# A change to a kernel

A Trainium2 kernel in raw Bass. Each change is traced through the code before it is run; then its result is given, and at the end why.

## The inputs

The reference program's inputs, by name, type and shape:

~~~text
x: float32 [256, 512]
src: int32 [4096]
dst: int32 [4096]
edge_weight: float32 [4096]
L0_gnn_weight: float32 [512, 512]
L0_gnn_bias: float32 [512]
L0_mix_Wq: float32 [512, 512]
L0_mix_bq: float32 [512]
L0_mix_Wk: float32 [512, 512]
L0_mix_bk: float32 [512]
L0_mix_Wv: float32 [512, 512]
L0_mix_bv: float32 [512]
L0_mix_Wp: float32 [512, 512]
L0_mix_bp: float32 [512]
L0_ffn_r_w1: float32 [512, 128]
L0_ffn_r_b1: float32 [128]
L0_ffn_r_w2: float32 [128, 3]
L0_ffn_r_b2: float32 [3]
L0_ffn_wq0: float32 [512, 512]
L0_ffn_wk0: float32 [512, 512]
L0_ffn_wv0: float32 [512, 512]
L0_ffn_wo0: float32 [512, 512]
L0_ffn_wq1: float32 [512, 512]
L0_ffn_wk1: float32 [512, 256]
L0_ffn_wv1: float32 [512, 256]
L0_ffn_wo1: float32 [512, 512]
L0_ffn_wq2: float32 [512, 512]
L0_ffn_wk2: float32 [512, 64]
L0_ffn_wv2: float32 [512, 64]
L0_ffn_wo2: float32 [512, 512]
L1_gnn_Wm: float32 [512, 256]
L1_gnn_bm: float32 [256]
L1_gnn_W1: float32 [512, 128]
L1_gnn_b1: float32 [128]
L1_gnn_gamma: float32 [128]
L1_gnn_beta: float32 [128]
L1_gnn_W2: float32 [128, 512]
L1_gnn_b2: float32 [512]
L1_mix_Wq: float32 [512, 512]
L1_mix_Wk: float32 [512, 512]
L1_mix_Wv: float32 [512, 512]
L1_mix_Wo: float32 [512, 512]
L1_mix_omega_q: float32 [64, 64]
L1_mix_omega_k: float32 [64, 64]
L1_ffn_router_w1: float32 [128, 512]
L1_ffn_router_b1: float32 [128]
L1_ffn_router_w2: float32 [8, 128]
L1_ffn_router_b2: float32 [8]
L1_ffn_norm_s_w: float32 [512]
L1_ffn_norm_s_b: float32 [512]
L1_ffn_norm_t_w: float32 [512]
L1_ffn_norm_t_b: float32 [512]
L1_ffn_sp_in_w: float32 [4, 1536, 512]
L1_ffn_sp_in_b: float32 [4, 1536]
L1_ffn_sp_out_w: float32 [4, 512, 512]
L1_ffn_sp_out_b: float32 [4, 512]
L1_ffn_tq_w: float32 [4, 512, 512]
L1_ffn_tq_b: float32 [4, 512]
L1_ffn_tk_w: float32 [4, 512, 512]
L1_ffn_tk_b: float32 [4, 512]
L1_ffn_tv_w: float32 [4, 512, 512]
L1_ffn_tv_b: float32 [4, 512]
L1_ffn_tp_w: float32 [4, 512, 512]
L1_ffn_tp_b: float32 [4, 512]
L1_ffn_cross_in_w: float32 [1536, 512]
L1_ffn_cross_in_b: float32 [1536]
L1_ffn_cross_out_w: float32 [512, 512]
L1_ffn_cross_out_b: float32 [512]
L1_ffn_norm_mlp_w: float32 [512]
L1_ffn_norm_mlp_b: float32 [512]
L1_ffn_mlp_w1: float32 [2048, 512]
L1_ffn_mlp_b1: float32 [2048]
L1_ffn_mlp_w2: float32 [512, 2048]
L1_ffn_mlp_b2: float32 [512]
~~~

## The kernel

This version passes the check below. Parts that the changes do not touch are left out, as marked.

~~~python
from contextlib import ExitStack
import numpy as np
import concourse.bass as bass
from concourse import mybir
ALU = mybir.AluOpType
ACT = mybir.ActivationFunctionType
AX = mybir.AxisListType
F32 = mybir.dt.float32
BF16 = mybir.dt.bfloat16
I32 = mybir.dt.int32
F32R = mybir.dt.float32r
P = 128
N = 256
D = 512
H = 8
NT = N // P
DC = D // P
HP = H // 2
# ... lines 19 to 21 left out
EG = 4
GROUPS = EC // EG
DEFERRED = 5
PLAIN_ORDER = [6, 7, 5]
# ... lines 26 to 28 left out
K0, K1 = 3, 4
SMALLEST = 2.0 ** -120
EPS = 1e-5
SCALE = 0.125
MASKED = -1e30
RAW = 19
# ... lines 35 to 113 left out
    return first, width, holds
RING_AT, RING_WIDTH, RING_HOLDS = ring()
def loads_until(n):
    return sum(RING_HOLDS[m] is not None for m in range(n % RAW, n + 1, RAW))
# ... lines 118 to 123 stand in the diff
LN_IN0, LN_FFN, LN_IN1, LN_GRAPH, LN_X3, LN_Z, LN_MLP = range(7)
def build(nc, x, edges, gate, cols, rows, router_rows, routers, omegas, weights, ffn_w, sp_w, tm_w,
          sp_cols, tm_cols, sp_row, tm_row, out):
    with ExitStack() as ctx:
        def sb(name, shape, dt=F32):
            return ctx.enter_context(nc.sbuf_tensor(name, shape, dt))
        def sem(name):
            return ctx.enter_context(nc.semaphore(name))
        wraw = sb("wraw", [P, RAW, D])
        wh = sb("wh", [P, SPLIT, DC, D], F32R)
        wl = sb("wl", [P, SPLIT, DC, D], F32R)
        rslot = sb("rslot", [P, ROWS, D])
        X = sb("X", [P, NT, D])
        XN = sb("XN", [P, NT, D])
        ZN = sb("ZN", [P, NT, D])
# ... lines 139 to 147 left out
        K = sb("K", [P, DC, N])
        V = sb("V", [P, NT, HP, P + 1])
# ... lines 150 to 160 left out
        big2 = sb("big2", [P, 1024])
# ... lines 162 to 164 left out
        ident = sb("ident", [P, P])
# ... lines 166 to 177 left out
        dst16 = sb("dst16", [P, 2, EG, N], BF16)
        edge_f = sb("edge_f", [P, 2, EC])
        ew = sb("ew", [P, 4, EC])
        ew16 = sb("ew16", [P, 2, EC], BF16)
        ewr = sb("ewr", [P, 2, EC], F32R)
        gmax = sb("gmax", [P, 4])
# ... lines 184 to 190 stand in the diff
        rowsum = sb("rowsum", [P, NT])
        rsum = sb("rsum", [P, NT])
        valid = sb("valid", [P, NT])
        nmax = sb("nmax", [P, H, NT])
        psum_ = sb("psum_", [P, H, NT])
        rprob = sb("rprob", [P, NT, H])
        den = sb("den", [P, NT, H])
        pool_t = sb("pool_t", [P, NT, DC])
        pool_c = sb("pool_c", [P, DC])
        hid_c = sb("hid_c", [P, 1])
        r = sb("r", [1, 64])
        ridx = sb("ridx", [1, 4], I32)
        hotlo5 = big2[:, 512:1024].bitcast(BF16).rearrange("p (c n) -> p c n", c=EG)
        hot6, hot7 = [b[:, :, :].rearrange("p a n -> p (a n)").bitcast(BF16).rearrange("p (c k n) -> p c k n", c=EG, k=4)
                      for b in (PR, PT)]
        hotlo6, hotlo7 = [b[:, :, :].rearrange("p t n -> p (t n)").bitcast(BF16).rearrange("p (c n) -> p c n", c=EG)
                          for b in (attT, att)]
        cnt, adj = XN[:, 0, :].rearrange("p (t n) -> p t n", t=NT), XN[:, 1, :].rearrange("p (t n) -> p t n", t=NT)
        hg = ZN
# ... lines 210 to 228 left out
        raw_loaded = [sem(f"raw_loaded{i}") for i in range(RAW)]
        high_done = sem("high_done")
        low_done = [sem("low_by_pool"), sem("low_by_vector")]
        high_taken = sem("high_taken")
        full_form = sem("full_form")
        split_high = sem("split_high")
        split_low = sem("split_low")
        q_high, q_low, k_high = sem("q_high"), sem("q_low"), sem("k_high")
        row_loaded = [sem(f"row_loaded{i}") for i in range(ROWS)]
        full = [sem(f"bank_full{i}") for i in range(ROTATING)]
        read = [sem(f"bank_read{i}") for i in range(ROTATING)]
        acc_full, acc_read = sem("acc_full"), sem("acc_read")
        x_loaded = [sem(f"x_loaded{t}") for t in range(NT)]
        edges_loaded, params_loaded = sem("edges_loaded"), sem("params_loaded")
        scol_loaded, tcol_loaded = sem("scol_loaded"), sem("tcol_loaded")
        consts = sem("consts")
        gate_max, gate_neg, gate_exp = sem("gate_max"), sem("gate_neg"), sem("gate_exp")
        hots_src, hots_src_by_vector = sem("hots_src"), sem("hots_src_by_vector")
        hots_dst, hots_weighted = sem("hots_dst"), sem("hots_weighted")
        weight_parts = sem("weight_parts")
        hots_plain, hots_scaled = sem("hots_plain"), sem("hots_scaled")
        hots_used, sums_full = sem("hots_used"), sem("sums_full")
# ... lines 251 to 257 stand in the diff
        phi_in, phi_exp, phi_ready = sem("phi_in"), sem("phi_exp"), sem("phi_ready")
        score_max, sums_inverted = sem("score_max"), sem("sums_inverted")
        heads_high = sem("heads_high")
        heads_low = [sem("heads_low_by_vector"), sem("heads_low_by_pool")]
        logit_max, logit_exp, route_ready = sem("logit_max"), sem("logit_exp"), sem("route_ready")
        out_ready, out_stored = sem("out_ready"), sem("out_stored")
        dve_step = sem("dve_step")
        def bank(job):
            return banks[TURN[job][1]]
        def filled(eng, job):
            eng.wait_ge(full[TURN[job][1]], TURN[job][0] + 1)
        def stored(eng, job):
            eng.wait_ge(read[TURN[job][1]], TURN[job][0] + 1)
        def full_of(job):
            return full[TURN[job][1]]
# ... lines 273 to 276 left out
        def low_ready(eng, k):
            if k in LOW_ON_VECTOR:
                eng.wait_ge(low_done[1], LOW_ON_VECTOR.index(k) + 1)
            else:
                eng.wait_ge(low_done[0], LOW_ON_POOL.index(k) + 1)
        def raw(k, choice=None):
            at = RING_AT[k] % RAW
            if RING_WIDTH[k] == 1:
                return wraw[:, at, :]
            return wraw[:, bass.ds(choice + at, 1), :].rearrange("p a n -> p (a n)")
# ... lines 287 to 304 left out
        def column(name, i=0):
            return col[:, COLS[name][0] + i:COLS[name][0] + i + 1]
        def by_pair(ap):
            return ap.rearrange("p (h n) -> p h n", h=HP)
        def token(t):
            return slice(t * P, (t + 1) * P)
        def by_pairs(tile, j):
            return tile[:, 2 * j:2 * j + 2, :].rearrange("p c n -> p (c n)")
        def lows_there(eng, name, j):
            if name in LOWS_BY_VECTOR:
# ... lines 315 to 322 stand in the diff
            for t in range(NT):
                sp.dma_start(X[:, t, :], x[t * P:(t + 1) * P, :]).then_inc(x_loaded[t], 16)
            index = {}
            def load_row(name):
# ... lines 327 to 337 left out
            def load_quarter(w, c, choice=0):
# ... lines 339 to 359 left out
            for w in WEIGHTS:
# ... lines 361 to 380 left out
                if w == "mix_v":
                    sp.dma_start(col[:, :], cols).then_inc(params_loaded, 16)
                if w == "mix_p":
                    sp.dma_start(router_w[:, :, :], routers).then_inc(params_loaded, 16)
                    sp.dma_start(rrow[:, :], router_rows).then_inc(params_loaded, 16)
                    sp.wait_ge(consts, ALL_CONSTS)
                    for i in range(2):
                        for b in range(2):
                            sp.dma_start(omega[64 * b:64 * b + 64, i, 64 * b:64 * b + 64], omegas[i, :, :])\
                              .then_inc(params_loaded, 16)
            for t in range(NT):
                sp.wait_ge(out_ready, t + 1)
                sp.dma_start(out[t * P:(t + 1) * P, :], ZN[:, t, :]).then_inc(out_stored, 16)
            sp.wait_ge(out_stored, 16 * NT)
        @block.tensor
        def _(pe):
            mm, transpose = nc.tensor.matmul, nc.tensor.transpose
            def take(job):
                turn, b = TURN[job]
                if turn:
                    pe.wait_ge(read[b], turn)
                return banks[b]
            def keep_warm(n, ps=acc[0]):
                for _ in range(n):
                    mm(ps[:, 0:P], ident[:, :], ident[:, :], start=True, stop=True)
# ... lines 406 to 414 left out
            def with_low(ps, w, src, t):
                for c in range(DC):
                    last = mm(ps[:, :], src[1][:, c, token(t)], parts(quarter(w, c))[0], start=False, stop=c == DC - 1)
                last.then_inc(full_of(f"{w}.{t}"), 1)
# ... lines 419 to 434 left out
            def turn_tile(prefix, src, n, t):
                pe.wait_ge(ln_out, 2 * n + t + 1)
                ps = take(f"{prefix}.{t}")
                for c in range(DC):
                    last = transpose(ps[:, token(c)], src[:, t, token(c)], ident[:, :])
                last.then_inc(full_of(f"{prefix}.{t}"), 1)
            def to_features(prefix, src, n):
                for t in range(NT):
                    turn_tile(prefix, src, n, t)
# ... lines 444 to 452 left out
            def both_tiles(w, src):
                pss = [take(f"{w}.{t}") for t in range(NT)]
                for c in range(DC + LAG):
# ... lines 456 to 466 left out
                    for t in range(NT):
                        mm(pss[t][:, :], src[0][:, b, token(t)], low, start=False, stop=False)
                        last = mm(pss[t][:, :], src[1][:, b, token(t)], high, start=False, stop=b == DC - 1)
                        if b == DC - 1:
                            last.then_inc(full_of(f"{w}.{t}"), 1)
            def routed_halves(w, src, high, low):
                pss = [take(f"{w}.{j}") for j in range(2)]
                def passes(c, w_part, x_part, begin=False, end=False):
                    for j in range(2):
# ... lines 476 to 479 left out
                        if end:
                            last.then_inc(full_of(f"{w}.{j}"), 1)
# ... lines 482 to 509 left out
            def per_feature(w, src, j, job=None, heads=None):
# ... lines 511 to 516 left out
                features_with_low(ps, w, src, j, range(DC)).then_inc(full_of(job or f"{w}.{j % 2}"), 1)
            def fresh_features(w, jobs, src, high, low):
# ... lines 519 to 528 left out
                for j in range(2):
                    features_with_low(pss[j], w, src, j, (2, 3)).then_inc(full_of(jobs[j]), 1)
            def turn_chunks(prefix, pss, src, n, t):
                pe.wait_ge(ln_out, 2 * n + t + 1)
                for j in range(2):
                    for f in range(2):
                        at = f * N + t * P
                        last = transpose(pss[j][:, at:at + P], src[:, t, token(2 * j + f)], ident[:, :])
                    if t == NT - 1:
                        last.then_inc(full_of(f"{prefix}.{j}"), 1)
# ... lines 539 to 545 left out
            def edge_group(g):
                if g in SOURCES_BY_VECTOR:
                    pe.wait_ge(hots_src_by_vector, SOURCES_BY_VECTOR.index(g) + 1)
                else:
                    pe.wait_ge(hots_src, EG * (g + 1))
                pe.wait_ge(hots_weighted, g + 1)
                h, _ = hots(g)
                for c in range(EG):
                    for t in range(NT):
                        last = mm(acc[t][:, :], h[:, c, 0, token(t)], h[:, c, 2:4, :], start=g == c == 0, stop=False,
                                  skip_group_check=True)
                last.then_inc(hots_used, 1)
            def late_counts():
                ps = take("cnt.late")
                for g in PLAIN_ORDER:
                    pe.wait_ge(hots_plain, PLAIN_ORDER.index(g) + 1)
                    h, _ = hots(g)
                    for c in range(EG):
                        for t in range(NT):
                            last = mm(ps[:, t * N:(t + 1) * N], h[:, c, 0, token(t)], h[:, c, 1, :],
# ... lines 566 to 576 stand in the diff
                if end:
                    last.then_inc(sums_full, 1)
            def linear_sums(name, kphi, first):
                pe.wait_ge(phi_ready, first + 2)
                for i in range(2):
                    ps = take(f"{name}.kv.{i}")
                    for p in range(2):
                        for t in range(NT):
                            last = mm(ps[:, p * (P + 1):(p + 1) * (P + 1)], kphi[:, t, token(2 * i + p)],
                                      V[:, t, 2 * i + p, :], start=t == 0, stop=t == NT - 1)
                    last.then_inc(full_of(f"{name}.kv.{i}"), 1)
            def linear_products(name, qphi, first):
# ... lines 589 to 591 left out
                for n in range(2 * NT):
# ... lines 593 to 598 left out
                    last.then_inc(full_of(f"{name}.num.{n}"), 1)
            def turn_heads(name, t):
# ... lines 601 to 605 left out
                last.then_inc(full_of(f"{name}.oT.{t}"), 1)
# ... lines 607 to 609 left out
            def router_hidden(n):
                pe.wait_ge(params_loaded, 16 * 7)
                if n == 0:
                    pe.wait_ge(pool_read, 3)
                else:
                    stored(pe, "r1.sum")
                ps = take(f"r{n}.hid")
                for c in range(DC):
                    last = mm(ps[:, 0:1], router_w[:, n, token(c)], pool_c[:, c:c + 1], start=c == 0, stop=c == DC - 1)
                last.then_inc(full_of(f"r{n}.hid"), 1)
            def router_logits(n):
                stored(pe, f"r{n}.hid")
                ps = take(f"r{n}.out")
                a, b = COLS[f"r{n}_w2"]
                mm(ps[0:1, 0:b - a], hid_c[:, :], col[:, a:b], start=True, stop=True)\
                    .then_inc(full_of(f"r{n}.out"), 1)
            def attention(name, behind_scores):
                a, causal = ATTENTIONS.index(name), name == "tm"
                def scores(pair):
# ... lines 629 to 639 left out
                    if not causal:
                        for t in range(NT):
                            at, last_tile = slice(t * N, (t + 1) * N), t == NT - 1
                            for q, k in ((0, 0), (0, 1), (1, 0)):
                                for i in range(2):
                                    last = mm(pss[i][:, at], halves_of(QR[q], token(t))[i],
                                              halves_of(KR[k], slice(None))[i], start=t == q == k == 0, stop=q == 1,
                                              skip_group_check=True)
                                    if last_tile and q == 1:
                                        last.then_inc(full_of(f"{name}.s{pair[i]}"), 1)
# ... lines 650 to 654 left out
                    for i in range(2):
# ... lines 656 to 658 left out
                        last.then_inc(full_of(f"{name}.s{pair[i]}"), 1)
                def turn_probs(h):
# ... lines 661 to 664 left out
                    last.then_inc(full_of(f"{name}.t{h}"), 1)
                def values(p):
# ... lines 667 to 671 left out
                    at = p % 2 * N
                    for t in range(NT):
                        skip = P if causal and t == 1 else 0
                        for i, h in enumerate(pair_of(p)):
                            s = slice(64 * i, 64 * i + 64)
                            last = mm(acc[p // 2][s, at + skip:at + N], V[:, t, p, s],
                                      PT[:, h % 4, t * N:(t + 1) * N - skip], start=at == t == 0,
                                      stop=at > 0 and t == NT - 1, skip_group_check=True)
                    if at:
                        last.then_inc(acc_full, 1)
                def spread_sums(j):
                    pe.wait_ge(sums_inverted, 2 * a + j + 1)
                    ps = take(f"{name}.r{j}")
# ... lines 685 to 691 stand in the diff
                        scores(pair_of(p))
                    if p == 1:
                        behind_scores()
                    for job in meanwhile(name, p):
# ... lines 696 to 713 left out
            transpose(take("gateT")[:, 0:P], gmax[:, 0:1].broadcast_to([P, P]), ident[:, :])\
                .then_inc(full_of("gateT"), 1)
# ... lines 716 to 743 left out
            def turn_table(job, table):
                ps = take(job)
                for t in range(NT):
                    for u in range(NT):
                        last = transpose(ps[:, u * N + t * P:u * N + (t + 1) * P], table[:, t, token(u)], ident[:, :])
                last.then_inc(full_of(job), 1)
            high_out(pe, "mix.oT.0")
            projected_0 = take("mix_p.0")
            with_high(projected_0, "mix_p", OT, 0)
# ... lines 753 to 755 left out
            with_low(projected_0, "mix_p", OT, 0)
            per_token("mix_p", OT, 1, "mix.oT")
            pe.wait_ge(adj_ready, 1)
            for u in range(NT):
                stored(pe, f"gnn.{u}")
            for t in range(NT):
                ps = take(f"adj.{t}")
                for u in range(NT):
# ... lines 764 to 774 stand in the diff
                    stored(pe, f"xT1.{t}")
            routed_halves("ffn_q", XT, lambda i: None, turned_whole)
            for j in range(2):
                per_feature("ffn_k", XT, j)
# ... lines 779 to 785 left out
            keep_warm(3)
            turn_tile("xT2", XN, LN_IN1, 0)
            keep_warm(3)
            ps = take("g.feat")
            for t in range(NT):
                high_out(pe, f"xT2.{t}")
                for c in range(DC):
                    for i, part in enumerate(graph_w(c * N, N)):
                        mm(ps[:, t * N:(t + 1) * N], XT[0][:, c, token(t)], part, start=t == c == i == 0, stop=False,
                           skip_group_check=True)
# ... lines 796 to 804 left out
            last.then_inc(full_of("g.feat"), 1)
# ... lines 806 to 809 left out
            for i, table in enumerate((attT, att)):
# ... lines 811 to 815 left out
                last.then_inc(full_of(f"g.msg.{i}"), 1)
# ... lines 817 to 824 left out
            last.then_inc(full_of("g.hid"), 1)
            for j in range(2):
                per_feature("per_q", XT, j)
            pe.wait_ge(ln_out, 2 * LN_GRAPH + 2)
# ... lines 829 to 831 left out
            last.then_inc(full_of("g.zT"), 1)
            for j in range(2):
                stored(pe, f"per_k.{j}")
            for job, lhs in (("kf", K), ("kn", ksq)):
                for t in range(NT):
# ... lines 837 to 843 left out
                    last.then_inc(full_of(f"per.{job}.{t}"), 1)
            for j in range(2):
                stored(pe, f"per_q.{j}")
            for job, rhs in (("qf", Q), ("qn", qsq)):
                for j in range(2):
# ... lines 849 to 852 left out
                    last.then_inc(full_of(f"per.{job}.{j}"), 1)
# ... lines 854 to 858 left out
            for t in range(NT):
                ps = take(f"g.out.{t}")
                three(ps[:, :], of(zT, slice(None), token(t)), graph_w(DC * (N + HID), D), True, False)
                mm(ps[:, :], ones, bias_parts[0], start=False, stop=False)
                mm(ps[:, :], ones, bias_parts[1], start=False, stop=True).then_inc(full_of(f"g.out.{t}"), 1)
            linear_products("per", qphi_p, 4)
            pss = []
            for t in range(NT):
                pe.wait_ge(x_graph, t + 1)
                pss.append(take(f"per_o.{t}"))
                mm(pss[t][:, :], ident[:, :], X[:, t, :], start=True, stop=False)
                turn_heads("per", t)
            for t in range(NT):
                high_out(pe, f"per.oT.{t}")
# ... lines 873 to 893 stand in the diff
                per_feature("sp_k", XT, j)
            per_token("sp_v", XT, 0)
            attention("sp", lambda: per_token("sp_v", XT, 1))
            per_feature("tm_k", XT2, 1)
# ... lines 898 to 908 left out
            keep_warm(8)
# ... lines 910 to 915 left out
            for t in range(NT):
# ... lines 917 to 924 left out
                last.then_inc(full_of(f"down.{t}"), 1)
        @block.vector
        def _(dve):
            v = nc.vector
            steps = [0]
            def link(ins):
                steps[0] += 1
                ins.then_inc(dve_step, 1)
                dve.wait_ge(dve_step, steps[0])
# ... lines 934 to 937 left out
            def ln_stats(n, t, src, width=D):
                link(v.bn_stats(bn[:, t, :], src[:, t, 0:width]))
                link(v.bn_aggr(mv[:, t, :], bn[:, t, :]))
                v.tensor_scalar(ve[:, t:t + 1], mv[:, t, 1:2], EPS, None, ALU.add).then_inc(ln_var, 1)
            def ln_apply(n, t, src, dst, width=D):
                dve.wait_ge(ln_rstd, 2 * n + t + 1)
                v.tensor_scalar(dst[:, t, 0:width], src[:, t, 0:width], mv[:, t, 0:1], rstd[:, t:t + 1],
                                ALU.subtract, ALU.mult).then_inc(ln_out, 1)
# ... lines 946 to 949 left out
            def source_hots(g):
                hots_free(dve, g)
                equal(hots(g)[0][:, :, 0, :], 0, g).then_inc(hots_src_by_vector, 1)
                if g == SOURCES_BY_VECTOR[-1]:
                    dve.wait_ge(hots_src_by_vector, len(SOURCES_BY_VECTOR))
                    dve.wait_ge(hots_dst, DEFERRED)
                    v.tensor_copy(gmax[:, 3:4], gmax[:, 2:3]).then_inc(read_of("iota"), 1)
# ... lines 957 to 960 left out
            def plain_hots(g):
                hots_free(dve, g)
                h, _ = hots(g)
                for c in range(EG):
                    for kind in range(2):
# ... lines 966 to 982 stand in the diff
                v.tensor_tensor(pair[1][:, :, token(t)], bank(job)[:, :].rearrange("p (c n) -> p c n", c=DC),
                                pair[0][:, :, token(t)].bitcast(F32), ALU.subtract).then_inc(read_of(job), 1)
            def chunks(ap, j):
                return ap[:, 2 * j:2 * j + 2, :]
            def by_chunk(job):
                return bank(job)[:, :].rearrange("p (c n) -> p c n", c=2)
            def value_row(t, name):
                job = f"{name}.{t}"
                filled(dve, job)
                v.tensor_tensor(V[:, t, :, 0:P], by_pair(bank(job)[:, :]), by_pair(row_there(name)), ALU.add)\
# ... lines 993 to 1002 left out
            def diagonals(name):
                for i in range(2):
                    job = f"{name}.kv.{i}"
                    filled(dve, job)
                    pairs, sums = slice(2 * i, 2 * i + 2), bank(job)[:, 0:2 * (P + 1)].rearrange("p (h n) -> p h n", h=2)
# ... lines 1008 to 1014 left out
            def linear_out(name, t):
                for n in (2 * t, 2 * t + 1):
# ... lines 1017 to 1019 left out
                    sums = bank(job)[:, 0:2 * (P + 2)].rearrange("p (k n) -> p k n", k=2)
                    inverse = den[:, t, 4 * i:4 * i + 4].rearrange("p (k b) -> p k b", k=2)
                    link(v.reciprocal(inverse, sums[:, :, P:P + 2]))
                    v.tensor_tensor(O[:, t, i * N:(i + 1) * N].rearrange("p (k b d) -> p k b d", k=2, b=2),
                                    sums[:, :, 0:P].rearrange("p k (b d) -> p k b d", b=2),
                                    inverse.unsqueeze(3).broadcast_to([P, 2, 2, 64]), ALU.mult).then_inc(read_of(job), 1)
# ... lines 1026 to 1029 left out
            def pooled():
                v.tensor_tensor(pool_c[:, :], pool_t[:, 0, :], pool_t[:, 1, :], ALU.add).then_inc(pool_read, 1)
            def route(n, k, groups, behind_max=lambda: None):
                w = k * groups
                a, b = (0, K0) if n == 0 else (K0, K0 + 2 * K1)
                lg, pr, hit, at = r[:, 0:w], r[:, 8:8 + w], r[:, 16:16 + w], r[:, 24:24 + groups]
# ... lines 1036 to 1039 left out
                v.tensor_reduce(r[:, 32:33], lg, AX.X, ALU.max, negate=True).then_inc(logit_max, 1)
# ... lines 1041 to 1045 left out
                for i in range(groups):
                    last = v.scalar_tensor_tensor(hit[:, i * k:(i + 1) * k], lg[:, i * k:(i + 1) * k],
                                                  r[:, 26 + i:27 + i], desc[:, 4 - k:4], ALU.is_ge, ALU.mult)
                link(last)
                link(v.tensor_reduce(at, grouped(hit), AX.X, ALU.max))
                v.tensor_scalar(ridx[:, 2 * n:2 * n + groups], at, 1.0, -1.0, ALU.max, ALU.add).then_inc(route_ready, 1)
            def spatial_low():
                for j in range(2):
                    job = f"sp_o.{j}"
                    dve.wait_ge(split_high, 5 + j)
                    for f in range(2):
                        c = 2 * j + f
                        last = v.scalar_tensor_tensor(SP[1][:, c, :], bank(job)[:, f * N:(f + 1) * N],
                                                      scol[:, 2 * DC + c:2 * DC + c + 1], SP[0][:, c, :].bitcast(F32),
                                                      ALU.add, ALU.subtract)
                    last.then_inc(read_of(job), 1)
            def attention(name, behind_scores, ahead_of_last=lambda: None, behind_probs=lambda: None):
                a, causal = ATTENTIONS.index(name), name == "tm"
# ... lines 1064 to 1072 stand in the diff
                        ps = bank(f"{name}.s{h}")
                        if causal:
                            v.tensor_reduce(nmax[:, h, 0:1], ps[:, 0:P], AX.X, ALU.max, negate=True)
                            v.tensor_reduce(nmax[:, h, 1:2], ps[:, N:2 * N], AX.X, ALU.max, negate=True)\
                                .then_inc(score_max, 1)
                        else:
                            v.tensor_reduce(nmax[:, h, :], ps[:, :].rearrange("p (t n) -> p t n", t=NT), AX.X, ALU.max,
# ... lines 1080 to 1093 left out
                for j in range(2):
                    dve.wait_ge(acc_full, 2 * a + j + 1)
                    stored(dve, f"{name}.r{j}")
                    v.tensor_tensor(O[:, j, :], acc[j][:, :], O[:, j, :], ALU.mult).then_inc(acc_read, 1)
                if name in LOWS_BY_VECTOR:
                    for j in range(2):
                        dve.wait_ge(heads_high, 2 * a + j + 1)
                        v.scalar_tensor_tensor(by_pairs(OT[1], j), O[:, j, :], 1.0, by_pairs(OT[0], j).bitcast(F32),
                                               ALU.mult, ALU.subtract).then_inc(heads_low[0], 1)
            def add_to_x(job):
                t = int(job[-1])
                filled(dve, job)
                v.tensor_tensor(X[:, t, :], bank(job)[:, :], X[:, t, :], ALU.add).then_inc(read_of(job), 1)
# ... lines 1107 to 1136 left out
            v.tensor_reduce(gmax[:, 0:1], ew[:, 0, :], AX.X, ALU.max).then_inc(gate_max, 1)
# ... lines 1138 to 1143 left out
            v.tensor_reduce(gmax[:, 1:2], bank("gateT")[:, 0:P], AX.X, ALU.max).then_inc(read_of("gateT"), 1)
            stored(dve, "gateT")
            v.tensor_scalar(gmax[:, 2:3], gmax[:, 1:2], 0.0, -1.0, ALU.max, ALU.mult).then_inc(gate_neg, 1)
# ... lines 1147 to 1150 left out
            v.tensor_tensor(ewr[:, 1, :], ew[:, 1, :], ewr[:, 0, :].bitcast(F32), ALU.subtract).then_inc(weight_parts, 1)
# ... lines 1152 to 1173 left out
            source_hots(2)
# ... lines 1175 to 1177 left out
            for j in range(2):
                job = f"mix_q.{j}"
                filled(dve, job)
                for f in range(2):
                    last = v.tensor_scalar(PR[:, 2 + j, f * N:(f + 1) * N], bank(job)[:, f * N:(f + 1) * N],
                                           column("mix_bq", 2 * j + f), None, ALU.add)
                last.then_inc(read_of(job), 1)
                elu_in(2 + j, job)
            source_hots(3)
            target_hots(4)
# ... lines 1188 to 1196 stand in the diff
                linear_out("mix", t)
            filled(dve, "cnt.late")
            v.tensor_scalar(cnt.rearrange("p t n -> p (t n)"), bank("cnt.late")[:, :], 1.0, None, ALU.min)\
                .then_inc(read_of("cnt.late"), 1)
# ... lines 1201 to 1215 left out
            v.tensor_reduce(deg[:, :], adj[:, :, :], AX.X, ALU.add).then_inc(deg_ready, 1)
# ... lines 1217 to 1234 left out
            for t in range(NT):
                pool_tile(f"xT1.{t}").then_inc(pool_read, 1)
            dve.wait_ge(pool_read, NT)
            pooled()
            dve.wait_ge(params_loaded, 16 * 7)
# ... lines 1240 to 1254 left out
            for j in range(2):
                job = f"ffn_q.{j}"
                dve.wait_ge(q_high, j + 1)
                v.scalar_tensor_tensor(chunks(QR[1], j), by_chunk(job), SCALE, chunks(QR[0], j).bitcast(F32), ALU.mult,
                                       ALU.subtract).then_inc(read_of(job), 1)
# ... lines 1260 to 1264 left out
            def ffn_values():
                filled(dve, "ffn_v.1")
                v.tensor_copy(V[:, 1, :, 0:P], by_pair(bank("ffn_v.1")[:, :])).then_inc(read_of("ffn_v.1"), 1)
# ... lines 1268 to 1277 left out
            v.tensor_tensor(mfeat, bank("g.feat")[:, :].rearrange("p (t n) -> p t n", t=NT),
                            brow[:, 0:N].unsqueeze(1).broadcast_to([P, NT, N]), ALU.add).then_inc(read_of("g.feat"), 1)
# ... lines 1280 to 1285 left out
            v.tensor_copy(V[:, 1, :, 0:P], by_pair(bank("per_v.1")[:, :])).then_inc(read_of("per_v.1"), 1)
# ... lines 1287 to 1309 left out
            def exp_out(u, dst):
                dve.wait_ge(phi_exp, 4 + u + 1)
                if u < 2:
                    ins = v.scalar_tensor_tensor(by_head(dst), PT[:, u, 0:H].unsqueeze(2).broadcast_to([P, H, 64]), 1e-8,
                                                 by_head(PR[:, u, :]), ALU.max, ALU.mult)
                else:
                    ins = v.scalar_tensor_tensor(dst, PT[:, u, :], 1e-8, PR[:, u, :], ALU.max, ALU.mult)
# ... lines 1317 to 1326 left out
            def add_graph(t):
                stored(dve, f"g.out.{t}")
                v.tensor_tensor(X[:, t, :], X[:, t, :], graph_out[:, t, :], ALU.add).then_inc(x_graph, 1)
            add_graph(0)
            linear_out("per", 0)
            add_graph(1)
# ... lines 1333 to 1350 stand in the diff
            dve.wait_ge(full_form, 2)
# ... lines 1352 to 1357 stand in the diff
            dve.wait_ge(scol_loaded, 16)
            v.tensor_scalar(scol[:, DC:2 * DC], scol[:, DC:2 * DC], SCALE, None, ALU.mult).then_inc(key_bias, 1)
            dve.wait_ge(key_bias, 1)
            for j in range(2):
                job = f"sp_q.{j}"
                dve.wait_ge(q_high, 2 * SPLIT_SCORES.index("sp") + j + 1)
                for f in range(2):
                    c = 2 * j + f
                    last = v.scalar_tensor_tensor(QR[1][:, c, :], bank(job)[:, f * N:(f + 1) * N], scol[:, c:c + 1],
                                                  QR[0][:, c, :].bitcast(F32), ALU.add, ALU.subtract)
# ... lines 1368 to 1400 left out
            for t in range(NT):
                job = f"cr_o.{t}"
                filled(dve, job)
                v.tensor_tensor(XN[:, t, :], bank(job)[:, :], XN[:, t, :], ALU.add).then_inc(read_of(job), 1)
# ... lines 1405 to 1423 left out
            for t in range(NT):
                job = f"down.{t}"
                filled(dve, job)
                v.tensor_tensor(ZN[:, t, :], bank(job)[:, :], X[:, t, :], ALU.add).then_inc(out_ready, 1)
        @block.scalar
        def _(act):
            s = nc.scalar
            def round_quarter(k, choice=None):
# ... lines 1432 to 1437 left out
                s.activation(parts(k)[0], raw(k, choice), ACT.Copy, scale=scale).then_inc(high_done, 1)
# ... lines 1439 to 1452 left out
            def scaled_hots(g):
                act.wait_ge(hots_plain, PLAIN_ORDER.index(g) + 1)
# ... lines 1455 to 1476 left out
            def attention(name, *meanwhile):
                a, causal = ATTENTIONS.index(name), name == "tm"
                quarters = [quarter(w, c) for w in meanwhile for c in range(DC)]
                for h in range(H):
                    act.wait_ge(score_max, H * a + h + 1)
# ... lines 1482 to 1536 left out
            s.copy(bank("iota")[:, 0:N], iota16[:, :]).then_inc(full_of("iota"), 1)
# ... lines 1538 to 1577 left out
            for j in range(2):
                filled(act, f"ffn_q.{j}")
                s.activation(QR[0][:, 2 * j:2 * j + 2, :].rearrange("p c n -> p (c n)"), bank(f"ffn_q.{j}")[:, :], ACT.Copy,
                             scale=SCALE).then_inc(q_high, 1)
# ... lines 1582 to 1593 left out
            take_whole("per_v.0", V[:, 0, :, 0:P], by_pair)
# ... lines 1595 to 1600 left out
            weight_high("per_o")
            for j in range(2):
                scaled(f"per_q.{j}", Q, j, qsq)
            for u, job in enumerate(both("per.kn", "per.qn")):
                performer_exp(u, job)
            act.wait_ge(att_ready, 1)
            for t in range(NT):
                job = f"g.out.{t}"
# ... lines 1609 to 1616 stand in the diff
            filled(act, "r1.hid")
            s.activation(hid_c[:, :], bank("r1.hid")[:, 0:1], ACT.Gelu, bias=column("r1_b1"),
                         scale=1.0 / N).then_inc(read_of("r1.hid"), 1)
            act.wait_ge(logit_max, 2)
            s.activation(r[:, 8:8 + 2 * K1], r[:, 0:2 * K1], ACT.Exp, bias=r[:, 32:33], accum_out=r[:, 34:35])\
                .then_inc(logit_exp, 1)
            for j in range(2):
# ... lines 1624 to 1626 left out
                shifted(f"xT3.{j}", XT[0], lambda c: column("ns_b", c), j, lambda c: column("ns_w", c))\
                    .then_inc(split_high, 1)
            act.wait_ge(route_ready, 2)
            weight_high("sp_q", choice=s.value_load(ridx[0:1, 2:3], min_val=0, max_val=K1 - 1))
# ... lines 1631 to 1664 left out
            for j in range(FC // 2):
# ... lines 1666 to 1669 left out
                for f in range(2):
                    last = s.activation(gf[j % 4][:, f, :], bank(job)[:, f * N:(f + 1) * N], ACT.Gelu,
                                        bias=column("up_b", 2 * j + f))
# ... lines 1673 to 1676 left out
        def _(pool):
# ... lines 1678 to 1682 left out
                pool.wait_ge(consts, made[0])
            def diagonal(tile):
                make(g.memset(tile[:, :], 0.0))
                make(g.affine_select(out=tile[:, :], in_=tile[:, :], compare_op=ALU.not_equal, fill=1.0, base=0,
# ... lines 1687 to 1694 stand in the diff
                    k = quarter(w, c)
                    if k in LOW_ON_POOL:
                        pool.wait_ge(high_done, k + 1)
                        hi, lo = parts(k)
                        g.tensor_tensor(lo, raw(k, choice), hi.bitcast(F32), ALU.subtract).then_inc(low_done[0], 1)
                        low_ready(pool, k)
            def heads_lows(name):
                for j in range(2):
                    pool.wait_ge(heads_high, 2 * ATTENTIONS.index(name) + j + 1)
                    g.tensor_tensor(by_pairs(OT[1], j), O[:, j, :], by_pairs(OT[0], j).bitcast(F32), ALU.subtract)\
                        .then_inc(heads_low[1], 1)
            def source_hots(n, cs=range(EG)):
                hots_free(pool, n)
                for c in cs:
                    e = n * EG + c
                    g.tensor_scalar(hots(n)[0][:, c, 0, :], iota16[:, :], edge_f[:, 0, e:e + 1], None, ALU.is_equal)\
                        .then_inc(hots_src, 1)
                    pool.wait_ge(hots_src, e + 1)
# ... lines 1713 to 1720 left out
            pool.wait_ge(ln_out, 2 * LN_IN0 + 2)
            weight_low("mix_v")
            weight_low("mix_k")
            source_hots(0, range(1, EG))
            weight_low("mix_q")
            weight_low("gnn")
# ... lines 1727 to 1731 left out
            make(g.memset(V[:, :, :, P:P + 1], 1.0))
            make(g.memset(halves[:, :], 0.0))
            for b in range(2):
                s = slice(64 * b, 64 * b + 64)
                make(g.memset(halves[s, s], 1.0))
# ... lines 1737 to 1750 stand in the diff
            rsqrt(LN_FFN)
            pool.wait_ge(route_ready, 1)
            weight_low("ffn_q", g.value_load(ridx[0:1, 0:1], min_val=0, max_val=K0 - 1))
            pool.wait_ge(low_done[1], LOW_ON_VECTOR.index(quarter("ffn_k", DC - 1)) + 1)
            for w in ("ffn_v", "ffn_o", "per_v", "graph"):
                weight_low(w)
            rsqrt(LN_IN1)
            for w in ("per_k", "per_q", "per_o"):
                weight_low(w)
# ... lines 1760 to 1763 left out
            g.tensor_scalar(ones, ident[0:1, :], 0.0, 1.0, ALU.mult, ALU.add).then_inc(graph_bias, 1)
# ... lines 1765 to 1772 left out
            pool.wait_ge(low_done[1], LOW_ON_VECTOR.index(quarter("sp_k", DC - 1)) + 1)
# ... lines 1774 to 1782 left out
            pool.wait_ge(ln_out, 2 * LN_MLP + 2)
# ... lines 1784 to 1851 left out
~~~

## The check

Each version is built for the chip and then run in the instruction-level simulator with its race detector on. The run must end, and the outputs must be finite and agree with the reference within bounds. A version can fail by a data race, a semaphore race, a deadlock, NaN or inf, wrong values, a read of memory that it has not written, or a refusal by the build. The simulator fills memory that was never written with NaN and refuses most reads of bytes that still belong to an earlier tile.

## Change 1, to the kernel above

~~~diff
--- before.py
+++ after.py
@@ -118,6 +118,7 @@
 def held_last(n):
     return next((RING_HOLDS[m] for m in range(n - RAW, -1, -RAW) if RING_HOLDS[m] is not None), None)
 LOW_ON_VECTOR = [4 * WEIGHTS.index(w) + c for w, cs in (("mix_v", (1, 3)), ("mix_k", (3,)), ("mix_q", (1, 3)), ("ffn_k", range(DC)),
+                                                        ("sp_q", (3,)),
                                                         ("sp_k", range(DC))) for c in cs]
 LOW_ON_POOL = [k for k in range(4 * len(WEIGHTS)) if k not in LOW_ON_VECTOR]
 HIGH = both("xT0", "mix.oT", "xT1", "xT2", "g.msg", "per.oT")
@@ -184,7 +185,7 @@
         bn = sb("bn", [P, NT, 6])
         mv = sb("mv", [P, NT, 2])
         ve = sb("ve", [P, NT])
-        rstd = sb("rstd", [P, NT])
+        rstd = sb("rstd", [P, 2 * NT])
         half = sb("half", [P, NT])
         deg = sb("deg", [P, NT])
         dinv = sb("dinv", [P, NT])
@@ -251,7 +252,7 @@
         dst_ready, late_sums, pool_read = sem("dst_ready"), sem("late_sums"), sem("pool_read")
         ln_var, ln_rstd, ln_out = sem("ln_var"), sem("ln_rstd"), sem("ln_out")
         key_bias = sem("key_bias")
-        x_graph = sem("x_graph")
+        x_graph, mean_scaled = sem("x_graph"), sem("mean_scaled")
         biases_added, graph_bias = sem("biases_added"), sem("graph_bias")
         deg_ready, dinv_ready = sem("deg_ready"), sem("dinv_ready")
         adj_ready, att_ready = sem("adj_ready"), sem("att_ready")
@@ -315,8 +316,6 @@
                 eng.wait_ge(heads_low[0], 2 * LOWS_BY_VECTOR.index(name) + j + 1)
             else:
                 eng.wait_ge(heads_low[1], 2 * LOWS_BY_POOL.index(name) + j + 1)
-        def spread(j):
-            return big2[:, j * 512:(j + 1) * 512].rearrange("p (t n) -> p t n", t=NT)
         block = ctx.enter_context(nc.Block())
         @block.sync
         def _(sp):
@@ -566,11 +565,11 @@
                                       start=g == PLAIN_ORDER[0] and c == t == 0,
                                       stop=g == PLAIN_ORDER[-1] and c == EG - 1, skip_group_check=True)
                 last.then_inc(full_of("cnt.late"), 1)
-            def edge_sums(g, cs):
+            def edge_sums(g, cs, ts=range(NT)):
                 pe.wait_ge(hots_scaled, SCALED_ORDER.index(g) + 1)
                 h, hlo = hots(g)
                 for c in cs:
-                    for t in range(NT):
+                    for t in ts:
                         src, end = h[:, c, 0, token(t)], g == SCALED_ORDER[-1] and c == EG - 1
                         for part in (h[:, c, 2, :], h[:, c, 3, :], hlo[:, c, :]):
                             last = mm(acc[t][:, N:], src, part, start=False, stop=False, skip_group_check=True)
@@ -685,7 +684,8 @@
                     for p in (2 * j, 2 * j + 1):
                         for t in range(NT):
                             at = p % 2 * N + t * P
-                            last = transpose(ps[:, at:at + P], spread(j)[:, t, token(p % 2)], ident[:, :])
+                            last = transpose(ps[:, at:at + P], rprob[:, t, 2 * p:2 * p + 2].unsqueeze(2).broadcast_to([P, 2, 64]),
+                                             ident[:, :])
                     last.then_inc(full_of(f"{name}.r{j}"), 1)
                 for p in range(HP + 2):
                     if p < HP:
@@ -764,11 +764,16 @@
                     last = mm(ps[:, :], adj[:, u, token(t)], hg[:, u, :], start=u == 0, stop=u == NT - 1)
                 last.then_inc(full_of(f"adj.{t}"), 1)
             edge_sums(6, range(EG))
-            to_features("xT1", XN, LN_FFN)
-            edge_sums(7, range(1))
+            turn_tile("xT1", XN, LN_FFN, 0)
+            edge_sums(7, range(1), range(1))
+            turn_tile("xT1", XN, LN_FFN, 1)
+            edge_sums(7, range(1), range(1, NT))
+            edge_sums(7, range(1, 2))
             router_hidden(0)
+            edge_sums(7, range(2, 3), range(1))
             router_logits(0)
-            edge_sums(7, range(1, EG))
+            edge_sums(7, range(2, 3), range(1, NT))
+            edge_sums(7, range(3, EG))
             edge_sums(5, range(EG))
             def turned_whole(i):
                 for t in range(NT):
@@ -873,21 +878,25 @@
                 with_high(pss[t], "per_o", OT, t, begin=False)
                 stored(pe, f"per.oT.{t}")
                 with_low(pss[t], "per_o", OT, t)
+            sums = take("r1.sum")
+            def pool_tokens(t):
+                stored(pe, f"per_o.{t}")
+                pe.wait_ge(mean_scaled, t + 1)
+                for c in range(DC):
+                    mm(sums[:, c:c + 1], X[:, t, token(c)], rstd[:, t:t + 1], start=t == c == 0, stop=False,
+                       skip_group_check=True)
+                return mm(sums[:, 0:DC], V[:, 0, 0, P:P + 1].broadcast_to([P, P]),
+                          pool_t[:, t, 0:1].broadcast_to([P, DC]), start=False, stop=t == NT - 1, skip_group_check=True)
+            pool_tokens(0)
             keep_warm(8)
-            sums = take("r1.sum")
-            for t in range(NT):
-                pe.wait_ge(ln_out, 2 * LN_X3 + t + 1)
-                for c in range(DC):
-                    last = mm(sums[:, c:c + 1], XN[:, t, token(c)], V[:, 0, 0, P:P + 1], start=t == c == 0,
-                              stop=t == NT - 1, skip_group_check=True)
-                if t == 0:
-                    keep_warm(2)
-            last.then_inc(full_of("r1.sum"), 1)
+            pool_tokens(1).then_inc(full_of("r1.sum"), 1)
+            keep_warm(3)
+            router_hidden(1)
+            pe.wait_ge(ln_out, 2 * LN_X3 + NT)
             turned = [take(f"xT3.{j}") for j in range(2)]
             turn_chunks("xT3", turned, ZN, LN_Z, 0)
-            router_hidden(1)
+            router_logits(1)
             turn_chunks("xT3", turned, ZN, LN_Z, 1)
-            router_logits(1)
             keep_warm(8)
             routed_halves("sp_q", XT, lambda i: pe.wait_ge(split_high, 1 + i), lambda i: pe.wait_ge(split_low, 2 + i))
             for j in range(2):
@@ -966,17 +975,17 @@
                         last = v.tensor_scalar(h[:, c, kind, :], iota16[:, :], edge_f[:, kind, g * EG + c:g * EG + c + 1],
                                                None, ALU.is_equal)
                 last.then_inc(hots_plain, 1)
-            def weight_low(w):
+            def weight_low(w, choice=None):
                 for c in range(DC):
                     k = quarter(w, c)
                     if k in LOW_ON_VECTOR:
                         dve.wait_ge(high_done, k + 1)
                         hi, lo = parts(k)
                         if w == "sp_k":
-                            v.scalar_tensor_tensor(lo, raw(k), SCALE, hi.bitcast(F32), ALU.mult, ALU.subtract)\
+                            v.scalar_tensor_tensor(lo, raw(k, choice), SCALE, hi.bitcast(F32), ALU.mult, ALU.subtract)\
                                 .then_inc(low_done[1], 1)
                         else:
-                            v.tensor_tensor(lo, raw(k), hi.bitcast(F32), ALU.subtract).then_inc(low_done[1], 1)
+                            v.tensor_tensor(lo, raw(k, choice), hi.bitcast(F32), ALU.subtract).then_inc(low_done[1], 1)
             def turned_low(prefix, pair, t):
                 job = f"{prefix}.{t}"
                 high_out(dve, job)
@@ -1064,9 +1073,7 @@
                 def invert_sums(j):
                     hs = slice(4 * j, 4 * j + 4)
                     stored(dve, f"{name}.s{4 * j + 3}")
-                    link(v.reciprocal(rprob[:, :, hs].rearrange("p t h -> p h t"), psum_[:, hs, :]))
-                    v.tensor_copy(spread(j).rearrange("p t (h n) -> p t h n", n=64),
-                                  rprob[:, :, hs].unsqueeze(3).broadcast_to([P, NT, 4, 64])).then_inc(sums_inverted, 1)
+                    v.reciprocal(rprob[:, :, hs].rearrange("p t h -> p h t"), psum_[:, hs, :]).then_inc(sums_inverted, 1)
                 for p in range(HP + 1):
                     for h in pair_of(p):
                         filled(dve, f"{name}.s{h}")
@@ -1188,9 +1195,9 @@
             for j in range(2):
                 elu_out(2 + j, qphi_m[:, 2 * j:2 * j + 2, :].rearrange("p c n -> p (c n)"))
             plain_hots(6)
-            source_hots(4)
             dve.wait_ge(consts, ALL_CONSTS)
             diagonals("mix")
+            source_hots(4)
             for g in PLAIN_ORDER[1:]:
                 plain_hots(g)
             for t in range(NT):
@@ -1333,18 +1340,30 @@
             linear_out("per", 1)
             for t in range(NT):
                 turned_low("per.oT", OT, t)
-            for t in range(NT):
-                filled(dve, f"per_o.{t}")
-                ln_stats(LN_X3, t, bank(f"per_o.{t}")[:, :].unsqueeze(1).broadcast_to([P, NT, D]))
+            def sums_of(t):
+                return bank(f"per_o.{t}")[:, :].unsqueeze(1).broadcast_to([P, NT, D])
+            def pooled_mean(t):
+                dve.wait_ge(ln_rstd, 2 * LN_X3 + t + 1)
+                v.scalar_tensor_tensor(pool_t[:, t, 0:1], mv[:, t, 0:1], -1.0, rstd[:, t:t + 1], ALU.mult, ALU.mult)\
+                    .then_inc(mean_scaled, 1)
             def normed_variance(t):
                 link(v.tensor_scalar(ve[:, t:t + 1], mv[:, t, 1:2], rstd[:, t:t + 1], rstd[:, t:t + 1], ALU.mult, ALU.mult))
                 v.tensor_scalar(ve[:, t:t + 1], ve[:, t:t + 1], EPS, None, ALU.add).then_inc(ln_var, 1)
-            for t in range(NT):
-                ln_apply(LN_X3, t, bank(f"per_o.{t}")[:, :].unsqueeze(1).broadcast_to([P, NT, D]), XN)
-                normed_variance(t)
+            filled(dve, "per_o.0")
+            ln_stats(LN_X3, 0, sums_of(0))
+            pooled_mean(0)
+            stored(dve, "per_o.0")
+            ln_apply(LN_X3, 0, X, XN)
+            filled(dve, "per_o.1")
+            ln_stats(LN_X3, 1, sums_of(1))
+            normed_variance(0)
+            pooled_mean(1)
+            stored(dve, "per_o.1")
+            ln_apply(LN_X3, 1, X, XN)
+            normed_variance(1)
             for t in range(NT):
                 dve.wait_ge(ln_rstd, 2 * LN_Z + t + 1)
-                v.tensor_scalar(ZN[:, t, :], XN[:, t, :], rstd[:, t:t + 1], None, ALU.mult).then_inc(ln_out, 1)
+                v.tensor_scalar(ZN[:, t, :], XN[:, t, :], rstd[:, NT + t:NT + t + 1], None, ALU.mult).then_inc(ln_out, 1)
             route(1, K1, 2, lambda: scale_shift("xT3.1", xsf, 1, "ns_w", "ns_b").then_inc(full_form, 1))
             dve.wait_ge(split_high, 1)
             scale_shift("xT3.0", xsf, 0, "ns_w", "ns_b").then_inc(full_form, 1)
@@ -1352,6 +1371,7 @@
             for j in range(2):
                 low_of(XT, chunks(xsf, j), j, 1 + j).then_inc(split_low, 1)
                 scale_shift(f"xT3.{j}", xtf, j, "nt_w", "nt_b").then_inc(read_of(f"xT3.{j}"), 1)
+            weight_low("sp_q", v.value_load(ridx[0:1, 2:3], min_val=0, max_val=K1 - 1))
             weight_low("sp_k")
             for j in range(2):
                 low_of(XT2, chunks(xtf, j), j, 3 + j).then_inc(split_low, 1)
@@ -1609,8 +1629,10 @@
                 filled(act, job)
                 s.activation(graph_out[:, t, :], bank(job)[:, :], ACT.Relu, scale=valid[:, t:t + 1]).then_inc(read_of(job), 1)
             turned_high("per.oT", OT)
-            for t in range(NT):
-                act.wait_ge(ln_out, 2 * LN_X3 + t + 1)
+            act.wait_ge(params_loaded, 16 * 7)
+            s.activation(hid_c[:, :], column("r1_b1"), ACT.Gelu)
+            for t in range(NT):
+                filled(act, f"per_o.{t}")
                 s.copy(X[:, t, :], bank(f"per_o.{t}")[:, :]).then_inc(read_of(f"per_o.{t}"), 1)
             filled(act, "r1.sum")
             s.copy(pool_c[:, :], bank("r1.sum")[:, 0:DC]).then_inc(read_of("r1.sum"), 1)
@@ -1687,8 +1709,9 @@
                                      pattern=[[-1, P]], channel_multiplier=1))
             def rsqrt(n):
                 for t in range(NT):
+                    at = NT * (n == LN_Z) + t
                     pool.wait_ge(ln_var, 2 * n + t + 1)
-                    g.tensor_tensor(rstd[:, t:t + 1], ve[:, t:t + 1], half[:, 0:1], ALU.pow).then_inc(ln_rstd, 1)
+                    g.tensor_tensor(rstd[:, at:at + 1], ve[:, t:t + 1], half[:, 0:1], ALU.pow).then_inc(ln_rstd, 1)
                     pool.wait_ge(ln_rstd, 2 * n + t + 1)
             def weight_low(w, choice=None):
                 for c in range(DC):
@@ -1737,14 +1760,14 @@
             make(g.memset(KV[:, :, :], 0.0))
             make(g.memset(omega[:, :, :], 0.0))
             assert made[0] == ALL_CONSTS
+            weight_low("mix_p")
+            pool.wait_ge(hots_plain, len(PLAIN_ORDER))
             for i, name in enumerate(("gnn", "mix_p")):
                 slot = BIAS_ROWS.index(name)
                 pool.wait_ge(row_loaded[slot % ROWS], 16 * (slot // ROWS + 1))
                 for t in range(NT):
                     g.tensor_tensor(X[:, t, :], X[:, t, :], row(name), ALU.add).then_inc(biases_added, 1)
                     pool.wait_ge(biases_added, NT * i + t + 1)
-            pool.wait_ge(hots_plain, 1)
-            weight_low("mix_p")
             pool.wait_ge(deg_ready, 1)
             g.tensor_tensor(dinv[:, :], deg[:, :], half[:, :], ALU.pow).then_inc(dinv_ready, 1)
             pool.wait_ge(dinv_ready, 1)
~~~

### Trace

1. The hunks, in order.
- `LOW_ON_VECTOR` gains ("sp_q", (3,)), which shifts the `low_done` indices.
- `rstd` grows to 2*NT columns.
- New semaphore `mean_scaled`.
- `spread` (a view of `big2`) is removed.
- `edge_sums` gets `ts`.
- `spread_sums` transposes a broadcast of `rprob`.
- Group 7's edge sums are interleaved with xT1 and router 0.
- r1.sum is now formed from `X`, `rstd`, `pool_t`; r1.hid and r1.out move before parts of xT3.
- The vector `weight_low` takes `choice`.
- `invert_sums` loses its copy.
- `source_hots(4)` moves behind `diagonals("mix")`.
- The LN_X3/LN_Z block is reordered and `ln_apply` reads `X`.
- Vector runs `weight_low("sp_q", ...)`.
- Scalar preloads Gelu into `hid_c`, and copies per_o on `filled` instead of `ln_out`.
- Pool `rsqrt` uses columns 2 and 3 for LN_Z.
- Pool bias adds move behind mix_p's lows.

2. `low_done`: does the vector order match the list? The list runs mix_v, mix_k, mix_q, ffn_k, sp_q 3, sp_k. Vector issues `weight_low("sp_q", ...)` just before `weight_low("sp_k")`. Pool skips the quarter by `if k in LOW_ON_POOL`, and its waits use `LOW_ON_VECTOR.index(...)`, recomputed. This closes.

3. Is `ridx` landed when vector does `v.value_load(ridx[0:1, 2:3]...)`? Vector itself writes it with `.then_inc(route_ready, 1)` and has no wait on that semaphore. After route(1), `scale_shift("xT3.0", ...)` raises `full_form` to 2 and `dve.wait_ge(full_form, 2)` precedes the load. The first increment comes inside route, the second after the `ridx` write. The Trainium skill states that VectorE's queue is strict FIFO and that updates fire on completion, so 2 covers the earlier write. Raw data and the high part are covered by `dve.wait_ge(high_done, k + 1)`.

4. `rprob` broadcast: for p, columns 2p and 2p+1, each repeated 64 times, equal what `spread(j)[:, t, token(p % 2)]` held for heads 4j+2(p%2). Same values. The reciprocal increments `sums_inverted`, so the count stays one per j. Overwrite by the next attention: vector waits `stored(dve, f"{name}.r{j}")` before going on, and that bank is full only after the transposes. Legality of a [P, 2, 64] operand in `transpose`: the output is [P, 128], 128 elements either way, and 3-D moving operands already occur. The builder's shape test for transpose is not printed, so a small doubt stays.

5. Edge sums of group 7: c0 t0, c0 t1, c1 both, c2 t0, c2 t1, c3 both. Each (c, t) comes once. `end` is true only for the last group, 5, with c = 3, so `sums_full` rises once. `pe.wait_ge(hots_scaled, ...)` for group 7 now comes before xT1.1 is turned. Whether scalar's scaled hots for 7 come before its read of xT1.1 lies in lines left out.

6. `source_hots(4)` behind `diagonals("mix")`: vector now waits for the filled mix.kv banks before raising `hots_src_by_vector` for group 4 and `read_of("iota")`. The place of `edge_group(4)` against `linear_sums("mix", ...)` on the tensor engine is left out. Nothing printed shows a cycle.

7. Pool bias adds: now after `weight_low("mix_p")` and `hots_plain` = 3. Vector's three `plain_hots` do not wait on `biases_added` in the printed lines. The row-loading lines are left out, so a cycle through them can be neither shown nor excluded.

8. `ln_var` with LN_X3 = 4 and LN_Z = 5: vector raises 9 in `ln_stats(LN_X3, 0)`, 10 in `ln_stats(LN_X3, 1)`, 11 and 12 in the two `normed_variance`. Pool awaits 9, 10, 11, 12 in that order. `ve` column 0 is rewritten only after `pooled_mean(0)` saw `ln_rstd` 9, so Pool has read it. LN_Z results go to columns 2 and 3, and vector reads `rstd[:, NT + t:NT + t + 1]`. Columns 0 and 1, which the tensor engine reads, stay intact. This closes.

9. r1.sum arithmetic: for each c, the sum over tokens of X*rstd, then ones times `pool_t` = -mean*rstd over columns 0:4. Start is set only at t = c = 0; it clears the bank's bits, so columns 1 to 3 first overwrite and then add. `V[:, 0, 0, P:P + 1]` holds 1.0 from the memset. `pool_t` comes under `mean_scaled` and `X` under `stored(pe, f"per_o.{t}")`. The value equals the old sum of normalised rows.

10. Turn order: `take` waits only on its own bank's `read`. Moving r1.hid and r1.out forward needs `stored(pe, "r1.sum")` and scalar's Gelu, neither of which needs xT3 in the printed lines. `hid_c` gets a preload from `column("r1_b1")` after `params_loaded` 112, the total of seven DMAs. The later write follows on the same engine behind `filled(act, "r1.hid")`. Router 0's reader of `hid_c` is ahead of `logit_max` 1. No fault.

11. The per_o banks. Old scalar: `act.wait_ge(ln_out, 2 * LN_X3 + t + 1)`, so both vector reads of the bank were over before the copy. New scalar: `filled(act, f"per_o.{t}")`, then `s.copy(X[:, t, :], bank(f"per_o.{t}")[:, :])`. New vector: `filled(dve, "per_o.0")`, then `ln_stats(LN_X3, 0, sums_of(0))`, whose `bn_stats` reads the same bank. Both engines are released by the same semaphore value. Is either ordered behind the other? Vector's `stored(dve, "per_o.0")` comes after the stats and `pooled_mean(0)`, so it orders only `ln_apply`. Scalar has no wait on `ln_var` or `mean_scaled` before the copy. Nothing orders them.

12. Could the bank be rewritten during `bn_stats`? `read_of` now rises from the copy alone, but the tensor engine passes `mean_scaled` t+1 in `pool_tokens(t)`, which follows the stats. Its r1.sum take, before that, has a bank of its own. Overwriting is closed; the two reads remain.

13. Does read against read matter? The Trainium skill's PSUM page says a ScalarE read and a VectorE read of one bank and quadrant at once raise a collision, reads against reads included, with wrong data. The two reads here cover all 128 partitions of the same bank. For t = 0 vector may arrive late from `turned_low`, but per_o.0 and per_o.1 are filled only after the matmuls behind `stored(pe, "per.oT.{t}")`, so vector is likely waiting too. The unchanged code orders such a pair: `dve.wait_ge(split_high, 1)` stands before vector reads xT3.0, although `scale_shift` takes no data from scalar's result. That speaks for a discipline the check enforces; whether the detector flags two reads is not printed.

14. Weighing. The unordered pair of reads in per_o.0, and again in per_o.1, is the only fault followed to its end on the printed lines. It belongs to a PSUM bank conflict. The possible cycles of steps 5 to 7 rest on unseen lines, and the values agree. The forecast is a bank conflict between scalar's copy and vector's `bn_stats`, with real room for a pass if only accesses with a write count.

Verdict before the run: it fails with a data race (chance of passing: 46 in 100).

### Result

The version was refused by the build.

~~~text
AssertionError: matmul: the stationary operand (lhsT) lowers to [[16, 128], [1, 2], [0, 64]], which must be a [K, M] pattern with exactly one free dimension (got 3 dims including the partition dim); slice or rearrange lhsT so its free dims merge (the compiler back end: "RHS AP can only have one free dimension")
  line 394, in build: @block.tensor
  line 785, in _: attention("ffn", lambda: per_token("ffn_v", XT, 1))
  line 704, in attention: spread_sums(0)
  line 687, in spread_sums: last = transpose(ps[:, at:at + P], rprob[:, t, 2 * p:2 * p + 2].unsqueeze(2).broadcast_to([P, 2, 64]),
~~~

## Trying a fix

The message refuses the stationary operand of the `transpose` in `spread_sums`, first met through `attention("ffn", ...)`. The operand `rprob[:, t, 2 * p:2 * p + 2].unsqueeze(2).broadcast_to([P, 2, 64])` lowers to [[16, 128], [1, 2], [0, 64]]: 128 partitions with a row of NT*H = 16, two heads at step 1, and 64 repeats at step 0. Steps 1 and 0 cannot merge. Step 4 judged it as a moving operand, but a transpose loads its input as lhsT, which may have one free dimension. The removed `spread` copy had supplied 128 contiguous columns. A repair can give each head its own 64-column operand and place its result on that head's 64 partitions, without bringing the copy back. The stationary operands in `pool_tokens` and `gateT` already have one free dimension.

~~~diff
--- before.py
+++ after.py
@@ -685,6 +685,8 @@
                         for t in range(NT):
                             at = p % 2 * N + t * P
-                            last = transpose(ps[:, at:at + P], rprob[:, t, 2 * p:2 * p + 2].unsqueeze(2).broadcast_to([P, 2, 64]),
-                                             ident[:, :])
+                            for i in range(2):
+                                last = mm(ps[64 * i:64 * i + 64, at:at + P],
+                                          rprob[:, t, 2 * p + i:2 * p + i + 1].broadcast_to([P, 64]), ident[:, :],
+                                          start=True, stop=True)
                     last.then_inc(full_of(f"{name}.r{j}"), 1)
                 for p in range(HP + 2):
~~~

Each stationary operand is now [[16, 128], [0, 64]], and multiplying by `ident` yields the transposed head on partitions 0 to 63 or 64 to 127, as `values` already places its outputs. Every product closes its own group, and the last one still raises the bank's semaphore once. The refusal hid everything after it: the two unordered reads of the `per_o` banks in step 11 and the waits of steps 5 to 7 remain the main risks. Chance of passing: 64 in 100.

The patched version failed with a data race.

~~~text
PsumBankConflict: PSUM bank conflict (core 0): Activation READ(bank3) and the earlier DVE READ(bank3) both use PSUM bank 3, partitions 0-31, and nothing orders them: the earlier instruction is DVE instruction #228 and engine Activation is only synchronized with DVE instructions through #226. Two engines may not access one 2048-byte PSUM bank within the same 32-partition quadrant at the same time, reads included and whether or not their bytes overlap (here partitions 0-127 on DVE and 0-127 on Activation): the bank is one single-ported RAM per partition and the hardware does not arbitrate. On trn2 the NEFF runs to completion and NRT reports TRAINIUM_NC_ERROR_TYPE_PSUM_COLLISION (NRT_EXEC_COMPLETED_WITH_ERR, code 1004), a colliding read can return corrupted data and a colliding Activation or DVE write is mostly dropped; measured for every pairing of a PE write, an Activation read or write and a DVE read or write in one block, clean across quadrants and across banks. Order the two with a semaphore wait, or put them on different banks. (neuron-cc's scheduler fences such pairs, in a pass c
~~~

### A second try, on top of the first

The refused operand is cured; the run now shows a second fault that it hid, the one step 11 found. The message names two reads of PSUM bank 3, partitions 0-127: Activation's, and DVE instruction #228, while Activation is synchronized only through #226. The message is cut and names no job. The pair is likely `s.copy(X[:, t, :], ...)` and `bn_stats` on `per_o.0`: before filling that bank the tensor engine waits for `per.oT.0`'s low read, which fits #226, with tile 1's as #227. The change replaced scalar's wait on `ln_out` by `filled(act, ...)`, the release vector also uses. A repair must put each copy behind the tile's statistics. `ln_var` 2 * LN_X3 + t + 1 (9 and 10) does so in both tiles, since its increment follows the linked `bn_stats`, and keeps the copy ahead of `ln_apply`.

~~~diff
--- before.py
+++ after.py
@@ -1636,4 +1636,5 @@
             for t in range(NT):
                 filled(act, f"per_o.{t}")
+                act.wait_ge(ln_var, 2 * LN_X3 + t + 1)
                 s.copy(X[:, t, :], bank(f"per_o.{t}")[:, :]).then_inc(read_of(f"per_o.{t}"), 1)
             filled(act, "r1.sum")
~~~

Both copies now follow the only vector reads of their bank, so the two engines no longer meet there. No cycle appears: vector raises 9 before it waits for copy 0 and 10 before it waits for copy 1. The waited counts are those Pool already awaits on `ln_var`, and increments 11 and 12 follow on the vector engine. A later fault may still be hidden, such as a wait resting on left-out lines or a bound on the outputs. Chance of passing: 77 in 100.

The patched version passed the check.

The run confirms that both faults are gone for the check; the patched version was not run on a chip. The last patch cures the conflict by ordering each copy behind its tile's statistics. It takes back the overlap of the copy with `bn_stats`, which was the conflict itself; the copy still comes before `ln_apply`. The second try says that a repair must put each copy behind the statistics, which is too strict: the message asks only for an order, and moving vector's `stored(dve, ...)` in front of `ln_stats` would give one as well. The `filled` kept in front of the new wait adds nothing, because vector raises `ln_var` after its own `filled`.

## Why change 1 failed

The deciding rule comes from the build's message: a stationary operand may have one free dimension. The Trainium skill's TensorE page gives `in.T @ identity` for a transpose and `lhsT.T @ rhs` with `lhsT` stationary, so the data of a transpose falls under that rule. Before the change, the `v.tensor_copy` into `spread(j)` wrote the repeats out, and `token(p % 2)` took adjacent columns.

The second fault was hidden behind the refusal. Its rule stands in the message of the run after the first try: two engines may not access one bank in the same quadrant at once, reads included, and the hardware does not arbitrate. Before the change, scalar's wait on `ln_out` put the copy behind vector's reads of the bank.

On a chip. The build refuses this version, so no program exists and nothing reaches a chip.

The trace in hindsight. Step 4 went wrong. It looked at this very operand, then argued "128 elements either way, and 3-D moving operands already occur". The element count does not decide, and the operand is stationary. Comparing its steps with those of `gmax[:, 0:1].broadcast_to([P, P])` would have shown the difference: that transpose input, accepted in the version before the change, has one free dimension at step 0. Step 14 then dropped the doubt.

Steps 11 and 13 hold. The pair of unordered reads that they named was real, and the run after the first try showed that the check does flag two reads, which step 13 had left open. It came second only because the build stopped first. The patched version orders the pair through `ln_var`.

Step 12 states that r1.sum has a bank of its own; no printed line gives that placement.

To carry over. When a change feeds a broadcast or regrouped view to a matmul or transpose, establish which input is stationary and write its pattern out as steps and counts; without `perf_mode=DoubleRow`, the stationary one must merge to a single free dimension, whatever its element count. When a change moves a PSUM read to an earlier wait, check that it is still ordered against every other engine's access to that bank in the same 32-partition quadrants, reads included.
